# A change to a kernel

A Trainium2 kernel in raw Bass. Each change is traced through the code before it is run; then its result is given, and at the end why.

## The reference

~~~python
import numpy as np
import jax
import jax.numpy as jnp
def _softmax(x, axis=-1):
    return jax.nn.softmax(x, axis=axis)
def _gelu(x):
    return jax.nn.gelu(x, approximate=True)
def _silu(x):
    return jax.nn.silu(x)
def _sigmoid(x):
    return jax.nn.sigmoid(x)
def _layernorm(x, axis=-1, eps=1e-05):
    m = jnp.mean(x, axis=axis, keepdims=True)
    v = jnp.var(x, axis=axis, keepdims=True)
    return (x - m) / jnp.sqrt(v + eps)
def _scatter_add(tgt, idx, src, axis=0):
    return tgt.at[idx].add(src)
def _segment_sum(src, seg, n):
    return jax.ops.segment_sum(src, seg, n)
kernel_name = 'mk_prb_d1_jaxref_r8_7efaf9'
def setup_inputs(seed: int=0):
    np.random.seed(seed)
    _w = jnp.asarray
    def _L0_attn_setup():
        import jax, jax.numpy as jnp
        import numpy as np
        import math
        N_HEADS = 16
        FACTOR = 5
        key = jax.random.key(seed)
        ks = jax.random.split(key, 9)
        B, T, D = (2, 256, 128)
        s = D ** (-0.5)
        return {'x': jax.random.normal(ks[0], (B, T, D), dtype=jnp.float32), 'Wq': jax.random.normal(ks[1], (D, D), dtype=jnp.float32) * s, 'bq': jnp.zeros((D,), dtype=jnp.float32), 'Wk': jax.random.normal(ks[2], (D, D), dtype=jnp.float32) * s, 'bk': jnp.zeros((D,), dtype=jnp.float32), 'Wv': jax.random.normal(ks[3], (D, D), dtype=jnp.float32) * s, 'bv': jnp.zeros((D,), dtype=jnp.float32), 'Wo': jax.random.normal(ks[4], (D, D), dtype=jnp.float32) * s, 'bo': jnp.zeros((D,), dtype=jnp.float32)}
    _L0_attn_in = _L0_attn_setup()
    def _L0_ffn_setup():
        import jax, jax.numpy as jnp
        import numpy as np
        import math
        MAX_NORM = 0.95
        CURVATURE = 1.0
        TOP_K = 2
        EPS = 1e-07
        def _project_to_ball(x):
            norm = jnp.clip(jnp.linalg.norm(x, axis=-1, keepdims=True), EPS, None)
            scale = jnp.where(norm > MAX_NORM, MAX_NORM / norm, jnp.ones_like(norm))
            return x * scale
        key = jax.random.key(seed)
        ks = jax.random.split(key, 8)
        B, N, D, E, F = (2, 256, 128, 8, 512)
        x = jax.random.normal(ks[0], (B, N, D), dtype=jnp.float32)
        c = jax.random.normal(ks[1], (E, D), dtype=jnp.float32)
        centroids = c / jnp.linalg.norm(c, axis=-1, keepdims=True) * 0.5
        Wp = jax.random.normal(ks[2], (D, D), dtype=jnp.float32) * 0.02
        bp = jnp.zeros((D,), dtype=jnp.float32)
        W1 = jax.random.normal(ks[3], (E, D, F), dtype=jnp.float32) * 0.02
        b1 = jnp.zeros((E, F), dtype=jnp.float32)
        W2 = jax.random.normal(ks[4], (E, F, D), dtype=jnp.float32) * 0.02
        b2 = jnp.zeros((E, D), dtype=jnp.float32)
        return {'x': x, 'centroids': centroids, 'Wp': Wp, 'bp': bp, 'W1': W1, 'b1': b1, 'W2': W2, 'b2': b2}
    _L0_ffn_in = _L0_ffn_setup()
    _d = {'L0_attn_x': _L0_attn_in['x'], 'L0_attn_Wq': _L0_attn_in['Wq'], 'L0_attn_bq': _L0_attn_in['bq'], 'L0_attn_Wk': _L0_attn_in['Wk'], 'L0_attn_bk': _L0_attn_in['bk'], 'L0_attn_Wv': _L0_attn_in['Wv'], 'L0_attn_bv': _L0_attn_in['bv'], 'L0_attn_Wo': _L0_attn_in['Wo'], 'L0_attn_bo': _L0_attn_in['bo'], 'L0_ffn_centroids': _L0_ffn_in['centroids'], 'L0_ffn_Wp': _L0_ffn_in['Wp'], 'L0_ffn_bp': _L0_ffn_in['bp'], 'L0_ffn_W1': _L0_ffn_in['W1'], 'L0_ffn_b1': _L0_ffn_in['b1'], 'L0_ffn_W2': _L0_ffn_in['W2'], 'L0_ffn_b2': _L0_ffn_in['b2']}
    _x0 = _d['L0_attn_x']
    _d['L0_attn_x'] = jax.random.normal(jax.random.fold_in(jax.random.key(seed), 1), (32, 256, 128), dtype=_x0.dtype)
    del _x0
    return _d
def reference(L0_attn_x, L0_attn_Wq, L0_attn_bq, L0_attn_Wk, L0_attn_bk, L0_attn_Wv, L0_attn_bv, L0_attn_Wo, L0_attn_bo, L0_ffn_centroids, L0_ffn_Wp, L0_ffn_bp, L0_ffn_W1, L0_ffn_b1, L0_ffn_W2, L0_ffn_b2):
    def _L0_attn_ref(x, Wq, bq, Wk, bk, Wv, bv, Wo, bo):
        import jax, jax.numpy as jnp
        import numpy as np
        import math
        N_HEADS = 16
        FACTOR = 5
        B, T, D = x.shape
        H = N_HEADS
        Hd = D // H
        scale = Hd ** (-0.5)
        def proj(W, b):
            return (x @ W + b).reshape(B, T, H, Hd).transpose(0, 2, 1, 3)
        q = proj(Wq, bq)
        k = proj(Wk, bk)
        v = proj(Wv, bv)
        q_norm = jnp.sum(jnp.abs(q), axis=-1)
        u = min(int(FACTOR * math.log(T)), T)
        _, index = jax.lax.top_k(q_norm, u)
        scores = jnp.einsum('bhqd,bhkd->bhqk', q, k) * scale
        causal = jnp.tril(jnp.ones((T, T), dtype=bool))
        scores = jnp.where(causal, scores, -jnp.inf)
        sel_scores = jnp.take_along_axis(scores, index[..., None], axis=2)
        sel_attn = jax.nn.softmax(sel_scores, axis=-1)
        sel_out = jnp.einsum('bhut,bhtd->bhud', sel_attn, v)
        attn_output = jnp.zeros_like(q)
        bI = jnp.arange(B)[:, None, None]
        hI = jnp.arange(H)[None, :, None]
        attn_output = attn_output.at[bI, hI, index].set(sel_out)
        out = attn_output.transpose(0, 2, 1, 3).reshape(B, T, D)
        return out @ Wo + bo
    def _L0_ffn_ref(x, centroids, Wp, bp, W1, b1, W2, b2):
        import jax, jax.numpy as jnp
        import numpy as np
        import math
        MAX_NORM = 0.95
        CURVATURE = 1.0
        TOP_K = 2
        EPS = 1e-07
        def _project_to_ball(x):
            norm = jnp.clip(jnp.linalg.norm(x, axis=-1, keepdims=True), EPS, None)
            scale = jnp.where(norm > MAX_NORM, MAX_NORM / norm, jnp.ones_like(norm))
            return x * scale
        B, N, D = x.shape
        E = centroids.shape[0]
        x_hyper = _project_to_ball(x @ Wp + bp)
        c_proj = _project_to_ball(centroids)
        x_norm_sq = jnp.sum(x_hyper * x_hyper, axis=-1)
        c_norm_sq = jnp.sum(c_proj * c_proj, axis=-1)
        x_norm_sq = jnp.clip(x_norm_sq, None, 0.99)
        c_norm_sq = jnp.clip(c_norm_sq, None, 0.99)
        dot = jnp.einsum('bnd,ed->bne', x_hyper, c_proj)
        diff_sq = jnp.maximum(x_norm_sq[..., None] + c_norm_sq - 2.0 * dot, 0.0)
        denom = (1.0 - x_norm_sq)[..., None] * (1.0 - c_norm_sq) + EPS
        arg = jnp.clip(1.0 + 2.0 * diff_sq / denom, 1.0 + EPS, None)
        dist = jnp.arccosh(arg)
        routing_logits = -dist / math.sqrt(CURVATURE)
        top_v, top_i = jax.lax.top_k(routing_logits, TOP_K)
        top_w = jax.nn.softmax(top_v, axis=-1)
        comb = jnp.sum(jax.nn.one_hot(top_i, E, dtype=x.dtype) * top_w[..., None], axis=2)
        h = jax.nn.gelu(jnp.einsum('bnd,edf->bnef', x, W1) + b1, approximate=False)
        y = jnp.einsum('bnef,efd->bned', h, W2) + b2
        out = jnp.einsum('bne,bned->bnd', comb, y)
        return out
    x = L0_attn_x
    xn = _layernorm(x, axis=-1)
    x = x + _L0_attn_ref(xn, L0_attn_Wq, L0_attn_bq, L0_attn_Wk, L0_attn_bk, L0_attn_Wv, L0_attn_bv, L0_attn_Wo, L0_attn_bo) + _L0_ffn_ref(xn, L0_ffn_centroids, L0_ffn_Wp, L0_ffn_bp, L0_ffn_W1, L0_ffn_b1, L0_ffn_W2, L0_ffn_b2)
    return x
_drawn_inputs = setup_inputs
def setup_inputs(seed=0):
    import zlib
    import numpy as np
    out = dict(_drawn_inputs(seed))
    spreads = {'L0_attn_bq': (0.0, 0.1),
     'L0_attn_bk': (0.0, 0.8),
     'L0_attn_bv': (0.0, 0.1),
     'L0_attn_bo': (0.0, 0.1),
     'L0_ffn_bp': (0.0, 0.1),
     'L0_ffn_b1': (0.0, 0.451),
     'L0_ffn_b2': (0.0, 0.1)}
    factors = {}
    for name, (base, spread) in spreads.items():
        noise = np.random.default_rng([zlib.crc32(name.encode()), seed]).standard_normal(out[name].shape)
        drawn = base * np.exp(spread * noise) if base else spread * noise
        out[name] = jnp.asarray(drawn.astype(out[name].dtype))
    for name, factor in factors.items():
        out[name] = (out[name] * factor).astype(out[name].dtype)
    return out
~~~

## The kernel

This version passes the check below. Parts that the changes do not touch are left out, as marked.

~~~python
import concourse.bass as bass
from concourse import mybir
from contextlib import ExitStack
import math
F32 = mybir.dt.float32
F32R = mybir.dt.float32r
BF16 = mybir.dt.bfloat16
I32 = mybir.dt.int32
U32 = mybir.dt.uint32
ALU = mybir.AluOpType
ACT = mybir.ActivationFunctionType
AX = mybir.AxisListType
P = 128
B, T, D = 32, 256, 128
H, HD = 16, 8
TOP_Q = min(int(5 * math.log(T)), T)
E, F = 8, 512
LN_EPS, EPS, MAX_NORM, MAX_SQ = 1e-5, 1e-7, 0.95, 0.99
TC = T // P
NT = B * TC
NTOK = B * T
# ... lines 22 to 28 left out
SPANS = ((0, 9), (9, 19), (19, B))
SN = SPANS[-1][0] * TC
TILE = 256
FULL = NTOK // TILE
LT = FULL + E - 1
LIST = LT * TILE
BW = D + 2
AW = BW + D
NOWHERE = 1 << 20
# ... lines 38 to 40 left out
WSLOTS = 3
SLOT_TILES = LT // WSLOTS
assert LT % WSLOTS == 0
BIG = 1e30
TINY = 1e-30
# ... lines 46 to 53 left out
class Chain:
    def __init__(self, eng, sem):
        self.eng, self.sem, self.n = eng, sem, 0
    def __call__(self, ins):
        self.n += 1
        ins.then_inc(self.sem, 1)
        self.eng.wait_ge(self.sem, self.n)
# ... lines 61 to 79 left out
class Space:
    def __init__(self, nc, stack, stage):
        self.nc, self.stack, self.stage = nc, stack, stage
    def sb(self, name, shape, dt=F32):
        return self.stack.enter_context(self.nc.sbuf_tensor(f"{self.stage}_{name}", shape, dt))
    def ps(self, name, shape, dt=F32):
        return self.stack.enter_context(self.nc.psum_tensor(f"{self.stage}_{name}", shape, dt))
    def sem(self, name):
        return self.stack.enter_context(self.nc.semaphore(f"{self.stage}_{name}"))
def ds(start, size):
    return bass.ds(start, size)
def prepare(nc, k, early, a):
    with ExitStack() as stack:
# ... lines 93 to 112 left out
        loaded, consts, chain_v, chain_g = s.sem("loaded"), s.sem("consts"), s.sem("chain_v"), s.sem("chain_g")
        cn_ready, cscale_ready, cproj_ready = s.sem("cn_ready"), s.sem("cscale_ready"), s.sem("cproj_ready")
        tposed, t_copied, products, parts_ready, parts_moved = (s.sem(n) for n in (
# ... lines 116 to 141 left out
        def _(g):
            chain = Chain(g, chain_g)
# ... lines 144 to 151 left out
            g.memset(k.later[:, :], -BIG)
            g.memset(k.ones_bf[:, :], 1.0)
            g.iota(ramp_i[:, :], pattern=[[1, T]], base=0, channel_multiplier=0)
            g.iota(k.expert_id[:, :], pattern=[[1, E]], base=0, channel_multiplier=0,
                   allow_small_or_imprecise_dtypes=True)
            g.iota(k.tile_start[:, :], pattern=[[TILE, LT]], base=0, channel_multiplier=0,
                   allow_small_or_imprecise_dtypes=True)
            g.iota(k.meta[:, :, 1, 0], pattern=[[P, NT]], base=0, channel_multiplier=1,
                   allow_small_or_imprecise_dtypes=True)
            g.iota(k.token_in_batch[:, :], pattern=[[P, TC]], base=0, channel_multiplier=1,
                   allow_small_or_imprecise_dtypes=True)
            for unused in (k.unused_a, k.unused_b):
                g.memset(unused[:, :, 0:D], 0.0)
                g.memset(unused[:, :, D + 1:], 0.0)
                last = g.memset(unused[:, :, D:D + 1], float(NOWHERE))
            chain(last)
            g.tensor_copy(k.token_row[:, :], ramp_i[:, :])
            g.affine_select(out=k.later[:, :], in_=k.later[:, :], compare_op=ALU.is_ge, fill=0.0,
                            base=-1, pattern=[[1, T]], channel_multiplier=-1)
            g.affine_select(out=k.ident[:, :], in_=k.ident[:, :], compare_op=ALU.not_equal, fill=1.0,
                            base=0, pattern=[[-1, P]], channel_multiplier=1)
            g.affine_select(out=k.minus_rest[:, :], in_=k.minus_rest[:, :], compare_op=ALU.is_ge, fill=0.0,
                            base=0, pattern=[[-1, P]], channel_multiplier=1)
            chain(g.affine_select(out=head_mask[:, :, :, :], in_=head_mask[:, :, :, :], compare_op=ALU.is_ge, fill=0.0,
                                  base=0, pattern=[[-HD * HG, NG], [-HD, HG], [0, TOP_Q]], channel_multiplier=1))
            chain(g.affine_select(out=head_mask[:, :, :, :], in_=head_mask[:, :, :, :], compare_op=ALU.is_ge, fill=0.0,
                                  base=HD - 1, pattern=[[HD * HG, NG], [HD, HG], [0, TOP_Q]], channel_multiplier=-1))
            g.tensor_tensor(pair_mask[:, :, :], head_mask[:, 0:2, :, :].rearrange("p g j r -> p g (j r)"),
                            head_mask[:, 2:4, :, :].rearrange("p g j r -> p g (j r)"), ALU.add).then_inc(consts, 1)
# ... lines 181 to 183 left out
        def _(v):
            chain = Chain(v, chain_v)
            v.wait_ge(loaded, 16 * len(loads))
            chain(v.tensor_tensor(cent_sq[:, :], cent[:, :], cent[:, :], ALU.mult))
            chain(v.tensor_reduce(cn[:, 0:1], cent_sq[:, :], AX.X, ALU.add))
            v.tensor_scalar(cn[:, 1:2], cn[:, 0:1], EPS * EPS, None, ALU.max).then_inc(cn_ready, 1)
            v.wait_ge(cscale_ready, 1)
            chain(v.tensor_scalar(cn[:, 3:4], cn[:, 2:3], MAX_NORM, 1.0, ALU.mult, ALU.min))
            v.tensor_scalar(cent_sq[:, :], cent[:, :], cn[:, 3:4], None, ALU.mult).then_inc(cproj_ready, 1)
# ... lines 193 to 198 left out
            v.tensor_tensor(c_tsq[:, :], c_t[:, :], c_t[:, :], ALU.mult).then_inc(t_copied, 1)
# ... lines 200 to 205 left out
            chain(v.tensor_copy(parts[:, 1, :], rest[:, :]))
            chain(v.tensor_tensor(rest[:, :], rest[:, :], parts[:, 1, :], ALU.subtract))
            v.tensor_copy(parts[:, 2, :], rest[:, :]).then_inc(parts_ready, 1)
            v.wait_ge(consts, 1)
            chain(v.tensor_tensor(k.own_mask[:, :], pair_mask[:, 0, :], pair_mask[:, 1, :], ALU.add))
            v.tensor_scalar(k.q_mask[:, :], k.own_mask[:, :], SCALE, None, ALU.mult)
# ... lines 212 to 223 left out
class Early:
    def __init__(self, nc, s, a):
        self.x_in = s.sb("x_in", [P, 2, 2, TC, D])
        self.x_loaded = [s.sem(f"x_loaded{i}") for i in range(2)]
        self.x_d = a["x"].rearrange("(w b) (c p) d -> p w (b c) d", p=P, b=2)
    def load(self, eng, pair):
# ... lines 230 to 235 stand in the diff
    GN = max(e - b for b, e in SPANS) * TC
    with ExitStack() as stack:
        s = Space(nc, stack, "project")
        xn = s.sb("xn", [P, XR, TC, D])
        xn_t = s.sb("xn_t", [P, 2, T])
# ... lines 241 to 243 left out
        roots = s.sb("roots", [P, B + LAG, 2, TC])
# ... lines 245 to 250 left out
        norm_sq = s.sb("norm_sq", [P, NT])
        qn_t = s.sb("qn_t", [P, 2, T])
# ... lines 253 to 279 left out
        ps_xt = s.ps("ps_xt", [P, 2, T])
# ... lines 281 to 285 left out
        xn_stored, w_loaded, w_stored = ([s.sem(f"{n}{i}") for i in range(2)] for n in ("xn_stored", "w_loaded", "w_stored"))
        (bias_stored, w_hi_made, w_made, stats_made, aggregated, var_ready, rstd_ready, xn_made, x_tposed, xt_copied,
         projected, kept) = (s.sem(n) for n in (
            "bias_stored", "w_hi_made", "w_made", "stats_made", "aggregated", "var_ready", "rstd_ready", "xn_made",
            "x_tposed", "xt_copied", "projected", "kept"))
        (shift_made, squared, summed, qn_tposed, qn_copied, topped, idx_stored, idx_loaded, idx_tposed, measured, chosen, ranked,
         place_links, rad_links, rad_made, root_made, last_made) = (s.sem(n) for n in (
# ... lines 293 to 310 left out
            return (b.n - lag) // GB, (b.n - lag) % GB
        def own(g):
# ... lines 313 to 325 stand in the diff
            return ap.unsqueeze(1).to_broadcast([P, n, E])
        @block.sync
        def _(sp):
# ... lines 329 to 341 left out
                sp.wait_ge(topped, (g + 1) * (RANKS + 1))
                sp.dma_start(idx_of[:, g, :], idx_f[:, g, :]).then_inc(idx_stored, 16)
            def load_idx(g):
                sp.wait_ge(idx_stored, 16 * (g + 1))
                sp.dma_start(idx_rows[g * 32:(g + 1) * 32, :], idx_quads[g * 32:(g + 1) * 32, :]).then_inc(idx_loaded, 16)
            def init_rest(list_d, tile, inited):
                sp.dma_start(list_d[NTOK:LIST, :].rearrange("(t p h) c -> p t (h c)", p=P, h=2),
                             tile.unsqueeze(1).to_broadcast([P, LT - FULL, tile.shape[1]])).then_inc(inited, 16)
            sp.dma_start(k.w_dram[:, 4 * F:WM].rearrange("(e p) m -> p e m", p=P), k.expert_bias[:, :, :]).then_inc(bias_stored, 16)
            load_w(pair_of(first))
            def step(w):
                i = w.mod(2)
                sp.wait_ge(xn_made, w.upto(each=2))
                sp.dma_start(xn_d[:, ds(w.n, 1), :, :].rearrange("p w c d -> p (w c) d"),
# ... lines 356 to 358 left out
                if w.after(1):
                    store_w(w.plus(-1))
                if w.plus(1).exists:
                    load_w(w.plus(1))
                if w.n == 5:
                    init_rest(k.rows_b_dram, k.unused_b[:, :, :].rearrange("p h c -> p (h c)"), k.b_inited)
                if w.n == 7:
                    init_rest(k.rows_a_dram, k.unused_a[:, :, :].rearrange("p h c -> p (h c)"), k.a_inited)
                if w.n == 9:
                    init_rest(k.partial_dram, k.zero_rows, k.partial_inited)
                g, at = w.n // 4 - 2, w.n % 4
                if g >= 0 and at == 2:
                    store_idx(g)
                if g >= 0 and at == 3:
# ... lines 373 to 378 left out
            store_idx(3)
# ... lines 380 to 387 stand in the diff
                sp.wait_ge(w_stored[i], 16 * (B // 4))
        @block.gpsimd
        def _(g_):
            def root(n):
# ... lines 392 to 396 left out
                g_.tensor_tensor(roots[:, n, first_col:last_col, :].rearrange("p a c -> p (a c)"),
                                 squares[:, n, first_col:last_col, :].rearrange("p a c -> p (a c)"),
                                 k.pow_mhalf[:, 0:(last_col - first_col) * TC], ALU.pow).then_inc(rstd_ready, 1)
                if n < B:
# ... lines 401 to 403 left out
                    g_.tensor_tensor(shift[:, n % XR, :], minus_mean[:, n % XR, :], roots[:, n, 0, :], ALU.mult
                                     ).then_inc(shift_made, 1)
            link = Chain(g_, measured)
            def measure(g, part):
                i, n, (b0, b1) = g % 2, width(g), SPANS[g]
                if part == 0:
                    g_.wait_ge(rstd_ready, b1 + LAG)
                    link(g_.tensor_scalar(xs[:, 0:n].rearrange("p (b c) -> p b c", c=TC), roots[:, b0 + LAG:b1 + LAG, 1, :],
# ... lines 412 to 456 left out
        def _(v):
            def moments(b, between, after):
# ... lines 459 to 473 left out
                v.tensor_scalar(squares[:, b.n, 0, :], mv[:, x, :, 1], LN_EPS, None, ALU.add).then_inc(var_ready, 1)
# ... lines 475 to 559 left out
            def radicand(n0, n1):
# ... lines 561 to 563 left out
                v.tensor_tensor(k.rad[:, :, own_n], k.rad[:, :, own_n], a_plus[:, :, own_n], ALU.mult).then_inc(rad_made, 1)
# ... lines 565 to 573 left out
            chain = Chain(v, place_links)
# ... lines 575 to 587 left out
            v.tensor_scalar(k.last_tile[:, :, :], k.last_tile[:, :, :], 0, None, ALU.max).then_inc(last_made, 1)
# ... lines 589 to 608 left out
        def _(pe):
# ... lines 610 to 626 left out
            def step(b):
# ... lines 628 to 636 left out
                for c in range(TC):
                    pe.matmul(ps_pr[i][:, c, 0:NP], k.ones_bf[0:3, :], k.bias3[:, 0:NP], start=True, stop=False)
# ... lines 639 to 643 left out
            for spans, columns in ((len(SPANS) - 1, slice(0, SN)), (len(SPANS), slice(SN, NT))):
                pe.wait_ge(chosen, spans * CHOICES)
                for j in range(2):
# ... lines 647 to 649 left out
                    last = pe.matmul(ps_cnt[j].rearrange("p (e n) -> p e n", e=E)[:, :, columns], k.ones_bf[:, :], mask,
                                     start=True, stop=True)
# ... lines 652 to 657 stand in the diff
                i = b.mod(2)
                act.wait_ge(x_tposed, b.upto())
                if b.after(2):
                    act.wait_ge(projected, b.upto(lag=2))
                act.activation(xn_t[:, i, :], ps_xt[:, i, :], ACT.Copy).then_inc(xt_copied, 1)
# ... lines 663 to 667 left out
            def norm(b):
# ... lines 669 to 673 left out
                for c in range(TC):
                    last = act.activation(xn[:, x, c, :], x_in[:, x // 2, x % 2, c, :], ACT.Identity,
                                          bias=shift[:, x, c:c + 1], scale=roots[:, b.n, 0, c:c + 1])
# ... lines 677 to 680 left out
            def step(b):
# ... lines 682 to 696 left out
                act.activation(k.qvg[:, ds(b.n * TC, TC), :], ps_pr[i][:, :, 0:KEEP], ACT.Copy)
                act.activation(k.k_t[:, ds(b.n * T, T)], ps_k[i][:, :], ACT.Identity, bias=k.b_cols[:, 0:1])
                for c in range(TC):
                    last = act.activation(sq[:, i, c, :], ps_pr[i][:, c, X0:NP], ACT.Square,
                                          accum_out=norm_sq[:, ds(b.n * TC + c, 1)])
                last.then_inc(kept, 1)
            batches(step)
            copy_sums(QB - 1)
# ... lines 705 to 712 stand in the diff
        self.w = s.sb("w", [P, WSLOTS, WM], F32R)
        self.w_d = k.w_dram[:, :].rearrange("(e p) m -> p e m", p=P)
        self.w1_loaded, self.w2_loaded = ([s.sem(f"{n}{i}") for i in range(WSLOTS)] for n in ("w1_loaded", "w2_loaded"))
    def load_up(self, eng, i, e):
        eng.dma_start(self.w[:, i, 0:2 * F].bitcast(F32), self.w_d[:, ds(e, 1), 0:2 * F].rearrange("p e m -> p (e m)")
                      ).then_inc(self.w1_loaded[i], 16)
    def load_down(self, eng, i, e):
        eng.dma_start(self.w[:, i, 2 * F:WM].bitcast(F32), self.w_d[:, ds(e, 1), 2 * F:WM].rearrange("p e m -> p (e m)")
                      ).then_inc(self.w2_loaded[i], 16)
    def load_first(self, eng, i):
        e = eng.value_load(self.k.tile_expert[:, i, 1:2], min_val=0, max_val=E - 1)
        self.load_up(eng, i, e)
        self.load_down(eng, i, e)
def attend(nc, k, slots, a):
    RX, RA, RB, LEAD = 4, 5, 6, 5
    with ExitStack() as stack:
# ... lines 729 to 732 left out
        probs = s.sb("probs", [SL, 2, NG, T])
# ... lines 734 to 744 left out
        n_started = s.sb("n_started", [1, 2, LT])
        u = s.sb("u", [P, 2, NT])
        usum = s.sb("usum", [P, NT])
# ... lines 748 to 755 left out
        ps_end = s.ps("ps_end", [P, 512])
        ps_at, ps_out = ps_end[:, 0:T], ps_end[:, T:2 * T]
        idx_loaded = [s.sem(f"idx_loaded{i}") for i in range(2)]
        x_loaded = [s.sem(f"x_loaded{i}") for i in range(RX)]
        a_loaded, a_sent = ([s.sem(f"{n}{i}") for i in range(RA)] for n in ("a_loaded", "a_sent"))
        b_loaded, b_sent = ([s.sem(f"{n}{i}") for i in range(RB)] for n in ("b_loaded", "b_sent"))
        (pick_made, q_gathered, q_masked, scored, maxed, exped, p_tposed,
         p_copied, valued, o_masked, o_turned, sel_made, placed, at_copied, out_made, based, back_made,
         inverted, a_meta, b_meta, weights_made, tables_made, tile_links, apart_made, back_too) = (s.sem(n) for n in (
# ... lines 765 to 783 left out
        def _(sp):
            def load_x(b):
# ... lines 786 to 788 left out
                sp.dma_start(x_in[:, i, :, :], x_d[:, ds(b.n, 1), :, :].rearrange("p b c d -> p (b c) d")
                             ).then_inc(x_loaded[i], 16)
            def load_idx(b):
# ... lines 792 to 794 left out
                sp.dma_start(idx_row[:, i, :], idx_d[ds(b.n, 1), :].to_broadcast([P, NS])).then_inc(idx_loaded[i], 16)
            def load_a(b):
# ... lines 797 to 799 left out
                sp.dma_start(row_a[:, i, :, 0:D], xn_d[:, ds(b.n, 1), :, :].rearrange("p b c d -> p (b c) d")
                             ).then_inc(a_loaded[i], 16)
            def load_b(b):
                i = b.n % RB
                if b.after(RB):
                    sp.wait_ge(b_sent[i], 32 * (b.n // RB))
                sp.dma_start(row_b[:, i, :, 0:D], xn_d[:, ds(b.n, 1), :, :].rearrange("p b c d -> p (b c) d")
                             ).then_inc(b_loaded[i], 16)
            def init_partial(e):
                partial_d = k.partial_dram[:, :].rearrange("(t p h) d -> t p (h d)", p=P, h=2)
                t = sp.value_load(k.last_tile[:, 1, e:e + 1], min_val=0, max_val=LT - 1)
                sp.dma_start(partial_d[ds(t, 1), :, :].rearrange("t p c -> (t p) c"), k.zero_rows).then_inc(k.partial_inited, 16)
            load_idx(first)
            load_idx(first.plus(1))
            load_x(first)
            load_b(first)
            load_b(first.plus(1))
# ... lines 817 to 819 left out
            for n in range(3, RB):
                load_b(first.plus(n))
# ... lines 822 to 827 stand in the diff
                if b.plus(2).exists:
                    load_x(b.plus(2))
# ... lines 830 to 837 stand in the diff
                slots.load_first(sp, j)
        @block.gpsimd
        def _(g):
            def scatter_a(b):
# ... lines 842 to 844 left out
                for c in range(TC):
                    g.indirect_dma_start(out=k.rows_a_dram[:, :], in_=row_a[:, i, c, :], in_offset=None,
                                         out_offset=bass.IndirectOffsetOnAxis(ap=k.place[:, n + c, 0:1], axis=0)
                                         ).then_inc(a_sent[i], 16)
            def scatter_b(b):
                i, n = b.n % RB, b.n * TC
                g.wait_ge(b_loaded[i], 16 * (b.n // RB + 1))
                g.wait_ge(b_meta, b.upto())
                for c in range(TC):
                    g.indirect_dma_start(out=k.rows_b_dram[:, :], in_=row_b[:, i, c, :], in_offset=None,
                                         out_offset=bass.IndirectOffsetOnAxis(ap=k.place[:, n + c, 1:2], axis=0)
                                         ).then_inc(b_sent[i], 16)
            g.wait_ge(k.b_inited, 16 * (E + 1))
            def step(b):
                if b.n == LEAD:
                    g.wait_ge(k.a_inited, 16 * (E + 1))
                scatter_b(b)
                if b.plus(-LEAD).exists:
                    scatter_a(b.plus(-LEAD))
            batches(step)
            for n in range(B - LEAD, B):
                scatter_a(first.plus(n))
            for i in range(RA):
                g.wait_ge(a_sent[i], 32 * len(range(i, B, RA)))
            for i in range(RB):
                g.wait_ge(b_sent[i], 32 * len(range(i, B, RB)))
            g.wait_ge(k.partial_inited, 16 * (E + 1))
        @block.vector
        def _(v):
            def select(b, c):
                i = b.mod(2)
# ... lines 876 to 883 left out
            def mask_q(b):
# ... lines 885 to 888 left out
                v.tensor_tensor(q_sel[:, i, :], ps_q, k.q_mask[:, :], ALU.mult).then_inc(q_masked, 1)
            def maxes(b):
# ... lines 891 to 894 left out
                for half in range(2):
                    v.tensor_reduce(minus_max[:, i, 2 * half:2 * half + 2], ps_s[:, 2 * half:2 * half + 2, :], AX.X, ALU.max,
                                    negate=True).then_inc(maxed, 1)
            def mask_o(b):
# ... lines 899 to 902 left out
                v.tensor_tensor(o_t[:, i, :], ps_ot, k.own_mask[:, :], ALU.mult).then_inc(o_masked, 1)
# ... lines 904 to 911 left out
            def normalise(b):
# ... lines 913 to 917 left out
                v.tensor_tensor(sel[:, i, :].rearrange("p (g w) -> p g w", g=NG), ps_o2.rearrange("p (g w) -> p g w", g=NG),
                                rden[:, i, :].unsqueeze(2).to_broadcast([SL, NG, HG * HD]), ALU.mult).then_inc(sel_made, 1)
            def base(b):
# ... lines 921 to 925 left out
                v.tensor_tensor(row_a[:, i, :, BW:AW], ps_out.rearrange("p (c d) -> p c d", d=D), x_in[:, b.n % RX, :, :], ALU.add
                                ).then_inc(based, 1)
            def meta_a(b):
                v.tensor_copy(row_a[:, b.n % RA, :, D:BW], k.meta[:, b.n * TC:(b.n + 1) * TC, 0, :]).then_inc(a_meta, 1)
            def meta_b(b):
# ... lines 931 to 933 left out
                v.tensor_copy(row_b[:, i, :, D:BW], k.meta[:, b.n * TC:(b.n + 1) * TC, 1, :]).then_inc(b_meta, 1)
            tile_link = Chain(v, tile_links)
            def weights(n0, n1):
                own = slice(n0, n1)
                tile_link(v.tensor_tensor(u[:, :, own], k.root[:, :, own], k.arg[:, :, own], ALU.add))
                tile_link(v.reciprocal(u[:, :, own], u[:, :, own]))
                tile_link(v.tensor_tensor(usum[:, own], u[:, 0, own], u[:, 1, own], ALU.add))
                tile_link(v.reciprocal(usum[:, own], usum[:, own]))
# ... lines 942 to 965 stand in the diff
            meta_b(first.plus(1))
# ... lines 967 to 976 left out
            def step(b):
# ... lines 978 to 987 left out
                v.reciprocal(rden[:, b.mod(2), :], den[:, b.mod(2), :]).then_inc(inverted, 1)
                normalise(b)
# ... lines 990 to 1000 stand in the diff
                    meta_b(b.plus(LEAD))
# ... lines 1002 to 1005 left out
        def _(act):
            def back(b):
# ... lines 1008 to 1010 left out
                for n in range(2):
                    last = act.activation(apart[:, n, :], k.token_row[0:SL, :], ACT.Abs,
                                          bias=k.minus_idx[:, ds(b.n * NG + 2 + n, 1)])
# ... lines 1014 to 1016 left out
            def exps(b, half):
                i = b.mod(2)
                act.wait_ge(maxed, b.upto(each=2, part=half))
# ... lines 1020 to 1032 left out
            def turned(b, half):
                i = b.mod(2)
                act.wait_ge(p_tposed, b.upto(each=2, part=half))
# ... lines 1036 to 1054 left out
        def _(pe):
# ... lines 1056 to 1069 left out
            def scores(b):
                i = b.mod(2)
                for g in range(NG):
                    if b.after(1) and g % 2 == 0:
                        pe.wait_ge(exped, b.upto(lag=1, each=2, part=g // 2))
# ... lines 1075 to 1081 left out
            def turn(b, half):
                i = b.mod(2)
                pe.wait_ge(exped, b.upto(each=2, part=half))
                if b.after(1):
                    pe.wait_ge(p_copied, b.upto(lag=1, each=2, part=half))
# ... lines 1087 to 1117 left out
            def output(b):
                i = b.mod(2)
                pe.wait_ge(at_copied, b.upto())
                pe.matmul(ps_out.rearrange("p (c d) -> p c d", c=TC), k.ones_bf[0:3, :],
                          k.bias3[:, BO0:NBR].unsqueeze(1).to_broadcast([3, TC, D]), start=True, stop=False)
                for c in range(TC):
# ... lines 1124 to 1129 stand in the diff
            turn(first, 0)
            def step(b):
# ... lines 1132 to 1147 left out
def experts(nc, k, slots, out):
    N = 2 * LT
    RING, PR, YT, YR, WR = 10, 4, 6, 8, WSLOTS
    with ExitStack() as stack:
# ... lines 1152 to 1170 left out
        rows_loaded = [s.sem(f"rows_loaded{i}") for i in range(RING)]
        partial_loaded = [s.sem(f"partial_loaded{i}") for i in range(PR)]
        scattered = [s.sem(f"scattered{i}") for i in range(YR)]
        x_tposed, x_hi_made, x_made, upped, gelued, h_hi_made, h_made, downed, y_made, y_tposed, y_copied = (s.sem(n) for n in (
# ... lines 1175 to 1178 left out
        partial_d = k.partial_dram[:, :].rearrange("(t p h) d -> t p (h d)", p=P, h=2)
# ... lines 1180 to 1308 left out
        def _(act):
            for j in range(N):
                i, n = j % 2, j % WR
                act.wait_ge(w2_loaded[n], 16 * (j // WR + 1))
                for half in range(2):
                    part = slice(2 * half, 2 * half + 2)
# ... lines 1315 to 1323 left out
                    act.activation(h_hi[:, i, part, :], h[:, i, part, :], ACT.Copy).then_inc(h_hi_made, 1)
        @block.vector
        def _(v):
# ... lines 1327 to 1334 left out
            def h_low(j):
                i = j % 2
                for half in range(2):
                    part = slice(2 * half, 2 * half + 2)
# ... lines 1339 to 1343 left out
            def y_add(j):
# ... lines 1345 to 1349 left out
                v.tensor_scalar(y_t[:, j % YT, :], ps_y[:, :], bias[:, n, FC:FC + 1], None, ALU.add).then_inc(y_made, 1)
            def y_copy(j):
                r, own = j % YR, rows_of(j)
# ... lines 1353 to 1356 left out
                if second(j):
                    v.wait_ge(partial_loaded[j % PR], 16 * len(range(j, LT - 1, -PR)))
# ... lines 1359 to 1374 left out
class Kept:
    def __init__(self, nc, s):
# ... lines 1377 to 1384 left out
        self.ones_bf = s.sb("ones_bf", [P, P], BF16)
        self.own_mask = s.sb("own_mask", [P, SL])
        self.q_mask = s.sb("q_mask", [P, SL])
        self.later = s.sb("later", [P, T], BF16)
        self.expert_id = s.sb("expert_id", [P, E])
        self.tile_start = s.sb("tile_start", [1, LT])
        self.meta = s.sb("meta", [P, NT, 2, 2])
        self.token_in_batch = s.sb("token_in_batch", [P, TC])
        self.token_row = s.sb("token_row", [P, T])
        self.unused_a = s.sb("unused_a", [P, 2, AW])
        self.unused_b = s.sb("unused_b", [P, 2, BW])
        self.zero_rows = self.unused_a[:, :, :].rearrange("p h c -> p (h c)")[:, D + 1:3 * D + 1]
        self.pow_mhalf = s.sb("pow_mhalf", [P, NT])
        self.pow_half = s.sb("pow_half", [P, 2 * NT])
        self.cent_sq = s.sb("cent_sq", [P, E])
        self.qvg = s.sb("qvg", [P, NT, KEEP])
        self.k_t = s.sb("k_t", [P, B * T])
        self.place = s.sb("place", [P, NT, 2], U32)
        self.tile_expert = s.sb("tile_expert", [1, WSLOTS, 2 * SLOT_TILES + 1], I32)
        self.arg = s.sb("arg", [P, 2, NT])
        self.rad = s.sb("rad", [P, 2, NT])
        self.root = s.sb("root", [P, 2, NT])
        self.starts = s.sb("starts", [P, 2, E])
        self.last_tile = s.sb("last_tile", [1, 2, E], I32)
        self.idx_col = s.sb("idx_col", [SL, P])
        self.minus_idx = s.sb("minus_idx", [SL, P])
        self.a_inited, self.b_inited, self.partial_inited = s.sem("a_inited"), s.sem("b_inited"), s.sem("partial_inited")
        self.xn_dram = nc.dram_tensor("xn_scratch", (NTOK, D), F32).ap()
        self.partial_dram = nc.dram_tensor("partial_scratch", (LIST, D), F32).ap()
        self.rows_a_dram = nc.dram_tensor("rows_a_scratch", (LIST, AW), F32).ap()
        self.rows_b_dram = nc.dram_tensor("rows_b_scratch", (LIST, BW), F32).ap()
        self.w_dram = nc.dram_tensor("w_scratch", (E * P, WM), F32).ap()
        self.idx_dram = nc.dram_tensor("idx_scratch", (B * H, TOP_Q), F32).ap()
    def q_of(self, b):
        return self.qvg[:, ds(b.n * TC, TC), 0:D]
# ... lines 1420 to 1446 left out
~~~

## The check

Each version is built for the chip and then run in the instruction-level simulator with its race detector on. The run must end, and the outputs must be finite and agree with the reference within bounds. A version can fail by a data race, a semaphore race, a deadlock, NaN or inf, wrong values, a read of memory that it has not written, or a refusal by the build. The simulator fills memory that was never written with NaN and refuses most reads of bytes that still belong to an earlier tile.

## Change 1, to the kernel above

~~~diff
--- before.py
+++ after.py
@@ -230,6 +230,13 @@
         i = pair.mod(2)
         eng.dma_start(self.x_in[:, i, :, :, :].rearrange("p b c d -> p (b c) d"),
                       self.x_d[:, ds(pair.n, 1), :, :].rearrange("p w c d -> p (w c) d")).then_inc(self.x_loaded[i], 16)
+def init_last(eng, k, j, experts_):
+    list_d, unused, inited = ((k.rows_a_dram, k.unused_a, k.a_inited), (k.rows_b_dram, k.unused_b, k.b_inited))[j]
+    tiles_d = list_d[:, :].rearrange("(t p h) c -> t p (h c)", p=P, h=2)
+    for e in experts_:
+        t = eng.value_load(k.last_tile[:, j, e:e + 1], min_val=0, max_val=LT - 1)
+        eng.dma_start(tiles_d[ds(t, 1), :, :].rearrange("t p c -> (t p) c"),
+                      unused[:, :, :].rearrange("p h c -> p (h c)")).then_inc(inited, 16)
 def project(nc, k, early, a):
     XR = 4
     RANKS, CHOICES, LAG = 11, 14, 5
@@ -313,13 +320,6 @@
             return slice(SPANS[g][0] * TC, SPANS[g][1] * TC)
         def width(g):
             return (SPANS[g][1] - SPANS[g][0]) * TC
-        def init_last(eng, j, experts_):
-            list_d, unused, inited = ((k.rows_a_dram, k.unused_a, k.a_inited), (k.rows_b_dram, k.unused_b, k.b_inited))[j]
-            tiles_d = list_d[:, :].rearrange("(t p h) c -> t p (h c)", p=P, h=2)
-            for e in experts_:
-                t = eng.value_load(k.last_tile[:, j, e:e + 1], min_val=0, max_val=LT - 1)
-                eng.dma_start(tiles_d[ds(t, 1), :, :].rearrange("t p c -> (t p) c"),
-                              unused[:, :, :].rearrange("p h c -> p (h c)")).then_inc(inited, 16)
         def over_experts(ap):
             return ap.unsqueeze(2).to_broadcast([P, ap.shape[1], E])
         def over_tokens(ap, n):
@@ -380,8 +380,7 @@
             load_idx(3)
             sp.wait_ge(idx_loaded, 64)
             sp.wait_ge(last_made, 1)
-            init_last(sp, 1, range(0, E // 2))
-            init_last(sp, 0, range(0, E // 2))
+            init_last(sp, k, 1, range(0, E // 2))
             sp.wait_ge(bias_stored, 16)
             for i in range(2):
                 sp.wait_ge(xn_stored[i], 16 * (B // 4))
@@ -652,6 +651,8 @@
             last.then_inc(ranked, 1)
             pe.wait_ge(idx_loaded, 16 * QB)
             pe.transpose(ps_idx[0:SL, :], idx_rows[:, :], k.ident[:, :]).then_inc(idx_tposed, 1)
+            for n in range(40):
+                pe.matmul(ps_xt[:, :, :], k.ones_bf[:, :], k.later[:, :].unsqueeze(1).to_broadcast([P, 2, T]), start=True, stop=True)
         @block.scalar
         def _(act):
             def copy_xt(b):
@@ -705,8 +706,7 @@
             act.wait_ge(rad_made, 2)
             act.activation(k.root[:, :, SN:NT], k.rad[:, :, SN:NT], ACT.Sqrt)
             act.wait_ge(last_made, 1)
-            init_last(act, 1, range(E // 2, E))
-            init_last(act, 0, range(E // 2, E))
+            init_last(act, k, 1, range(E // 2, E))
 class Slots:
     def __init__(self, nc, k, s):
         self.k = k
@@ -822,6 +822,7 @@
             for n in range(2):
                 load_a(first.plus(n))
             load_idx(first.plus(3))
+            init_last(sp, k, 0, range(0, E // 2))
             def step(b):
                 if b.plus(4).exists:
                     load_idx(b.plus(4))
@@ -830,8 +831,10 @@
                     load_a(b.plus(2))
                 if b.n > 0 and b.plus(LEAD).exists:
                     load_b(b.plus(LEAD))
-                if b.n < E:
-                    init_partial(b.n)
+                if b.n == 0:
+                    init_last(sp, k, 0, range(E // 2, E))
+                if 8 <= b.n < 8 + E:
+                    init_partial(b.n - 8)
             batches(step)
             sp.wait_ge(tables_made, 1)
             for j in range(WSLOTS):
@@ -942,24 +945,38 @@
                 for j in range(2):
                     last = v.tensor_tensor(k.meta[:, own, j, 1], u[:, j, own], usum[:, own], ALU.mult)
                 last.then_inc(weights_made, 1)
-            def tables():
-                for j in range(2):
-                    last = v.tensor_tensor(started[:, j, :, :], k.tile_start[:, :].unsqueeze(2).to_broadcast([1, LT, E]),
-                                           k.starts[0:1, j, :].unsqueeze(1).to_broadcast([1, LT, E]), ALU.is_ge)
-                tile_link(last)
-                tile_link(v.tensor_reduce(n_started[:, :, :], started[:, :, :, :], AX.X, ALU.add))
-                v.memset(k.tile_expert[:, :, 0:1], -1)
-                for j in range(2):
-                    last = v.tensor_scalar(k.tile_expert[:, :, 1 + j * SLOT_TILES:1 + (j + 1) * SLOT_TILES],
-                                           n_started[:, j, :].rearrange("o (w m) -> o w m", w=WSLOTS), -1.0, None, ALU.add)
-                last.then_inc(tables_made, 1)
-            def roots():
+            def tables(part):
+                if part < 2:
+                    last = v.tensor_tensor(started[:, part, :, :], k.tile_start[:, :].unsqueeze(2).to_broadcast([1, LT, E]),
+                                           k.starts[0:1, part, :].unsqueeze(1).to_broadcast([1, LT, E]), ALU.is_ge)
+                    if part == 1:
+                        tile_link(last)
+                elif part == 2:
+                    tile_link(v.tensor_reduce(n_started[:, :, :], started[:, :, :, :], AX.X, ALU.add))
+                else:
+                    v.memset(k.tile_expert[:, :, 0:1], -1)
+                    for j in range(2):
+                        last = v.tensor_scalar(k.tile_expert[:, :, 1 + j * SLOT_TILES:1 + (j + 1) * SLOT_TILES],
+                                               n_started[:, j, :].rearrange("o (w m) -> o w m", w=WSLOTS), -1.0, None, ALU.add)
+                    last.then_inc(tables_made, 1)
+            def late_weights(part):
                 own = slice(SN, NT)
-                tile_link(v.tensor_scalar(u[:, :, own], k.root[:, :, own], TINY, None, ALU.max))
-                tile_link(v.reciprocal(u[:, :, own], u[:, :, own]))
-                tile_link(v.tensor_tensor(u[:, :, own], u[:, :, own], k.rad[:, :, own], ALU.mult))
-                tile_link(v.tensor_tensor(u[:, :, own], u[:, :, own], k.root[:, :, own], ALU.add))
-                tile_link(v.tensor_scalar(k.root[:, :, own], u[:, :, own], 0.5, None, ALU.mult))
+                if part == 0:
+                    tile_link(v.tensor_scalar(u[:, :, own], k.root[:, :, own], TINY, None, ALU.max))
+                    tile_link(v.reciprocal(u[:, :, own], u[:, :, own]))
+                elif part == 1:
+                    tile_link(v.tensor_tensor(u[:, :, own], u[:, :, own], k.rad[:, :, own], ALU.mult))
+                    tile_link(v.tensor_tensor(u[:, :, own], u[:, :, own], k.root[:, :, own], ALU.add))
+                elif part == 2:
+                    tile_link(v.scalar_tensor_tensor(u[:, :, own], u[:, :, own], 0.5, k.arg[:, :, own], ALU.mult, ALU.add))
+                    tile_link(v.reciprocal(u[:, :, own], u[:, :, own]))
+                elif part == 3:
+                    tile_link(v.tensor_tensor(usum[:, own], u[:, 0, own], u[:, 1, own], ALU.add))
+                    tile_link(v.reciprocal(usum[:, own], usum[:, own]))
+                else:
+                    for j in range(2):
+                        last = v.tensor_tensor(k.meta[:, own, j, 1], u[:, j, own], usum[:, own], ALU.mult)
+                    last.then_inc(weights_made, 1)
             weights(0, SN)
             v.wait_ge(weights_made, 1)
             meta_b(first)
@@ -990,11 +1007,10 @@
                 if b.plus(3).exists:
                     select(b.plus(3), 0)
                     select(b.plus(3), 1)
-                if b.n == 3:
-                    roots()
-                    weights(SN, NT)
-                if b.n == 6:
-                    tables()
+                if 5 <= b.n < 10:
+                    late_weights(b.n - 5)
+                if 16 <= b.n < 20:
+                    tables(b.n - 16)
                 if b.plus(LEAD).n == SN // TC:
                     v.wait_ge(weights_made, 2)
                 if b.n > 0 and b.plus(LEAD).exists:
@@ -1124,6 +1140,9 @@
                     last = pe.matmul(ps_out[:, c * P:(c + 1) * P], at[:, i, c * P:(c + 1) * P], k.wo[:, :], start=False,
                                      stop=(c == TC - 1))
                 last.then_inc(out_made, 1)
+            for n in range(10):
+                pe.matmul(ps_end[:, :].rearrange("p (i t) -> p i t", i=2), k.ones_bf[:, :],
+                          k.later[:, :].unsqueeze(1).to_broadcast([P, 2, T]), start=True, stop=True)
             gather(first)
             scores(first)
             gather(first.plus(1))
~~~

### Trace

1. The diff, hunk by hunk.
   - `init_last` becomes a module function that takes `k`; its body is the same.
   - `project`, sp: list 1 (`rows_b`) keeps experts 0..3, and the list 0 call goes.
   - `project`, PE: 40 matmuls into `ps_xt` after the `ps_idx` transpose.
   - `project`, act: list 1 keeps experts 4..7, and the list 0 call goes.
   - `attend`, sp: list 0 experts 0..3 in the prologue and 4..7 in trip 0; `init_partial` moves from trips 0..7 to trips 8..15.
   - `attend`, vector: `tables` is cut into four parts in trips 16..19; `roots` plus late `weights` becomes `late_weights`, five parts in trips 5..9.
   - `attend`, PE: 10 matmuls into `ps_end` before `gather(first)`.

2. Counts of the init semaphores. `b_inited`: one `init_rest` (w.n == 5), four from sp, four from act: 9 × 16 = 144. The pool queue waits `16 * (E + 1)` = 144. `a_inited`: one `init_rest` (w.n == 7), four in the prologue of `attend`, four in trip 0: 144, the value waited at `b.n == LEAD`. `partial_inited`: one `init_rest` (w.n == 9), then `init_partial(0)` at trip 8 up to `init_partial(7)` at trip 15: 144. All three match.

3. Can a scatter reach `rows_a_dram` before its last-tile fill? `scatter_a(b.plus(-LEAD))` first exists at trip 5, and `if b.n == LEAD: g.wait_ge(k.a_inited, ...)` precedes it. Since 144 is the sum of all nine fills, it cannot be met with any share missing; the Trainium skill's page on DMA says that only the full 16 of each means its data has landed. The moved fills are ordered before every scatter.

4. Can the wait at trip 5 starve? sp must get through its prologue and trip 0. The prologue part of `init_last` has only `value_load` and DMA starts. Trip 0 issues `load_idx(4)`, `load_x(2)` and `load_a(2)` first; batch 2 is below RX=4 and RA=5, so no slot is reused for x or a. The index load's order against earlier work is unchanged, and pool work in trips 0..4 does not need `a_inited`. No cycle forms. At the other end, trip 15 issues the eighth partial fill before trips 16..31, while the pool queue waits for `partial_inited` only after its last scatter. No load waits on `partial_inited`, so that wait ends as well.

5. Operands of the moved fills: `k.last_tile`, `k.unused_a` and `k.rows_a_dram` belong to `Kept`, not to the closed stack of `project`. `last_tile` gets its last write before `last_made`, on which sp waits in `project` before its remaining `init_last`, so sp itself is already behind that write in `attend`. `unused_a` is written on the pool queue in `prepare`; `zero_rows` is a view of it and both are only read. Two fills may name the same tile, or a tile past FULL that `init_rest` wrote: both carry the same unused rows, which settles the values there but not their order, and moving them adds no new pair of writers. The same pairs were issued from sp and act before.

6. The 40 PE matmuls. `ps_xt` is [P,2,256] fp32 = 2048 bytes, one bank; output count 512, the limit. `ones_bf` is [128,128] bf16; the moving operand is `later` [128,256] bf16 repeated twice, [128,2,256]. Contraction is over 128 partitions in both. `later` holds 0 or -1e30, so the largest sum is -1.28e32, finite in fp32.

7. Is anyone still reading `ps_xt`? The printed reader is `act.activation(xn_t[:, i, :], ps_xt[:, i, :], ACT.Copy).then_inc(xt_copied, 1)`. The PE projection of batch 31 consumes `xn_t`, hence follows that copy; its exact wait is left out. The copy feeds projection, norms, choice and `pe.wait_ge(chosen, spans * CHOICES)` with all spans, which precedes the new loop. So the last copy has ended through data flow. Whether `ps_cnt` or `ps_idx` is a view of this bank stands in left-out lines 281 to 285; nothing printed shows it. The PE writes among themselves are ordered: the Trainium skill's page on TensorE says that matmuls start and complete in program order.

8. The 10 PE matmuls in `attend`. `ps_end` is [P,512], split as 2 × 256, the same operands, one bank. They are the first PE matmuls among the printed ones. Readers of `ps_at` and `ps_out` wait on `at`-side and `out_made` counts that later PE matmuls raise; the fillers raise none. Could leftover written-bits disturb `ps_out`? The bias matmul of `output` has `start=True` over all 256 columns, then accumulates; the skill's PSUM page says that this flag clears the whole bank's bits and overwrites. The fillers' values are therefore replaced in batch 0, as batch 30's are in batch 31.

9. `late_weights`, own = 38..63. Part 0: u = 1/max(root,TINY). Part 1: u = u·rad + root. Part 2: `(u * 0.5) + arg`, then reciprocal. Previously root was replaced by 0.5·u and u became root + arg, then reciprocal: the same expression with the store into `k.root` dropped. No printed reader of the late columns of `k.root` follows except the old `weights(SN, NT)`, now gone. Part 3 sums and inverts; part 4 multiplies into `meta`. Every dependent pair is separated by `tile_link`, including across parts, since parts 0..3 each end in a waited link. `scalar_tensor_tensor` has two fp32 SBUF inputs on partitions 0..127, the same quadrant, and an immediate: legal.

10. Is `meta` ready in time? `if b.plus(LEAD).n == SN // TC` is 19, so trip 14. Part 4 ran in trip 9 and raises `weights_made` from 1 to 2. `meta_b(19)` comes after the wait; `meta_a` of batch 19 and above comes later still, if it lies near its own batch (the call is in a left-out line, but its batch index cannot outrun the scatter lead). Trips 5..9 call `meta_b` for batches 10..14, columns 20..29, apart from 38..63. No value is read early.

11. `tables`. Trip 16 writes `started[:, 0]` [1,39,8], trip 17 writes `started[:, 1]` and links, trip 18 reduces to `n_started` with a link, trip 19 sets column 0 to -1 and writes columns 1..13 and 14..26 in each of 3 slots, raising `tables_made`. The unlinked first write is followed by a linked one on the strict-FIFO vector queue before trip 18. sp waits `tables_made` after trip 31, before `load_first`. Trip 19 exists, so it is met. The shape 3 × 13 = 39 = LT fits.

12. Weighing: the riskiest new access is the PE filler into `ps_xt`, closed by the `chosen` wait with its data-flow chain from the last `xt_copied`, with a residue in the unseen PSUM views. The init counts, the split arithmetic and the waits all agree. The forecast is a pass.

Verdict before the run: it passes the check (chance of passing: 86 in 100).

### Result

The version passed the check. It also gave the right result on a Trainium2 chip.

## Why change 1 passed

A near version produced NaN or inf:

~~~text
NonfiniteError: rows_a_scratch has 31104 nan elements, 47.093023255813954%
~~~

From that version to this one (the hunks that bear on the fault; 4 others are left out):

~~~diff
--- before.py
+++ after.py
@@ -161,7 +161,9 @@
             g.iota(k.token_in_batch[:, :], pattern=[[P, TC]], base=0, channel_multiplier=1,
                    allow_small_or_imprecise_dtypes=True)
-            g.memset(k.unused[:, :, 0:D], 0.0)
-            g.memset(k.unused[:, :, D + 1:], 0.0)
-            chain(g.memset(k.unused[:, :, D:D + 1], float(NOWHERE)))
+            for unused in (k.unused_a, k.unused_b):
+                g.memset(unused[:, :, 0:D], 0.0)
+                g.memset(unused[:, :, D + 1:], 0.0)
+                last = g.memset(unused[:, :, D:D + 1], float(NOWHERE))
+            chain(last)
             g.tensor_copy(k.token_row[:, :], ramp_i[:, :])
             g.affine_select(out=k.later[:, :], in_=k.later[:, :], compare_op=ALU.is_ge, fill=0.0,
@@ -230,9 +232,10 @@
                       self.x_d[:, ds(pair.n, 1), :, :].rearrange("p w c d -> p (w c) d")).then_inc(self.x_loaded[i], 16)
 def init_last(eng, k, j, experts_):
-    list_d, inited = ((k.rows_a_dram, k.a_inited), (k.rows_b_dram, k.b_inited))[j]
-    tiles_d = list_d[:, 0:BW].rearrange("(t p h) c -> t p h c", p=P, h=2)
+    list_d, unused, inited = ((k.rows_a_dram, k.unused_a, k.a_inited), (k.rows_b_dram, k.unused_b, k.b_inited))[j]
+    tiles_d = list_d[:, :].rearrange("(t p h) c -> t p (h c)", p=P, h=2)
     for e in experts_:
         t = eng.value_load(k.last_tile[:, j, e:e + 1], min_val=0, max_val=LT - 1)
-        eng.dma_start(tiles_d[ds(t, 1), :, :, :].rearrange("t p h c -> (t p) h c"), k.unused[:, :, :]).then_inc(inited, 16)
+        eng.dma_start(tiles_d[ds(t, 1), :, :].rearrange("t p c -> (t p) c"),
+                      unused[:, :, :].rearrange("p h c -> p (h c)")).then_inc(inited, 16)
 def project(nc, k, early, a):
     XR = 4
@@ -342,8 +345,7 @@
                 sp.wait_ge(idx_stored, 16 * (g + 1))
                 sp.dma_start(idx_rows[g * 32:(g + 1) * 32, :], idx_quads[g * 32:(g + 1) * 32, :]).then_inc(idx_loaded, 16)
-            def init_rest(list_d, inited):
-                for t in range(FULL, LT):
-                    sp.dma_start(list_d[t * TILE:(t + 1) * TILE, 0:BW].rearrange("(p h) c -> p h c", h=2), k.unused[:, :, :]
-                                 ).then_inc(inited, 16)
+            def init_rest(list_d, tile, inited):
+                sp.dma_start(list_d[NTOK:LIST, :].rearrange("(t p h) c -> p t (h c)", p=P, h=2),
+                             tile.unsqueeze(1).to_broadcast([P, LT - FULL, tile.shape[1]])).then_inc(inited, 16)
             sp.dma_start(k.w_dram[:, 4 * F:WM].rearrange("(e p) m -> p e m", p=P), k.expert_bias[:, :, :]).then_inc(bias_stored, 16)
             load_w(pair_of(first))
@@ -360,7 +362,9 @@
                     load_w(w.plus(1))
                 if w.n == 5:
-                    init_rest(k.rows_b_dram, k.b_inited)
+                    init_rest(k.rows_b_dram, k.unused_b[:, :, :].rearrange("p h c -> p (h c)"), k.b_inited)
                 if w.n == 7:
-                    init_rest(k.rows_a_dram, k.a_inited)
+                    init_rest(k.rows_a_dram, k.unused_a[:, :, :].rearrange("p h c -> p (h c)"), k.a_inited)
+                if w.n == 9:
+                    init_rest(k.partial_dram, k.zero_rows, k.partial_inited)
                 g, at = w.n // 4 - 2, w.n % 4
                 if g >= 0 and at == 2:
@@ -848,8 +858,8 @@
                                          out_offset=bass.IndirectOffsetOnAxis(ap=k.place[:, n + c, 1:2], axis=0)
                                          ).then_inc(b_sent[i], 16)
-            g.wait_ge(k.b_inited, 16 * (E + LT - FULL))
+            g.wait_ge(k.b_inited, 16 * (E + 1))
             def step(b):
                 if b.n == LEAD:
-                    g.wait_ge(k.a_inited, 16 * (E + LT - FULL))
+                    g.wait_ge(k.a_inited, 16 * (E + 1))
                 scatter_b(b)
                 if b.plus(-LEAD).exists:
@@ -1400,5 +1411,7 @@
         self.token_in_batch = s.sb("token_in_batch", [P, TC])
         self.token_row = s.sb("token_row", [P, T])
-        self.unused = s.sb("unused", [P, 2, BW])
+        self.unused_a = s.sb("unused_a", [P, 2, AW])
+        self.unused_b = s.sb("unused_b", [P, 2, BW])
+        self.zero_rows = self.unused_a[:, :, :].rearrange("p h c -> p (h c)")[:, D + 1:3 * D + 1]
         self.pow_mhalf = s.sb("pow_mhalf", [P, NT])
         self.pow_half = s.sb("pow_half", [P, 2 * NT])
~~~

Every list tile is loaded whole, so an unused row must be filled over its full width before the expert phase. For list A that width is `AW = BW + D` = 258. The kernel keeps this with `k.unused_a` of `[P, 2, AW]`, zeroed by `g.memset(unused[:, :, D + 1:], 0.0)`, and with `tiles_d = list_d[:, :]` in the `init_last` that this change moves.

The near version filled only `list_d[:, 0:BW]`, 130 columns. The other 128 of an unused row were never written. The message fits exactly: 256 × 258 = 66048 elements, and 31104 of them is 47.093 %, which is 243 unused rows × 128 columns. The other 13 rows were scattered in full. That the failing access is the load of one 256-row tile is likely; the message names the tensor and the count, not the access.

The moved fills must also precede the scatters, or they would erase them. One `init_rest` and eight `init_last` fills give 9 × 16 = 144, and `g.wait_ge(k.a_inited, 16 * (E + 1))` stands before the first `scatter_a`, at trip 5. The deciding rule comes from the check: the simulator fills memory that was never written with NaN. The order rests on the skill's DMA page: only the full increment means the data landed.

The trace in hindsight. Steps 2 and 3 decided it: 144 on `a_inited` needs all nine fills, and `scatter_a` starts behind that wait. The trace never compared the width of a fill with `AW`, the point on which the near version broke; step 1 noted that the body of `init_last` is unchanged, so the width carries over from the passing kernel, and step 5 checked who writes `unused_a` and that all fills carry the same rows. Step 7 left the PSUM views open, step 8 relied on unprinted waits of the `ps_at` readers, and step 10 on the unprinted `meta_a` call. The pass shows no conflict from the 40 and 10 added matmuls in the simulator, and the chip run gave the right result.

To carry over. When fills of unused rows are moved or reshaped, check both that they cover the full row width the later load reads, and that the summed increments make the scatters wait for every fill.
